# A change to a kernel

A Trainium2 kernel in raw Bass. Each change is traced through the code before it is run; then its result is given, and at the end why.

## The inputs

The reference program's inputs, by name, type and shape:

~~~text
x: float32 [16, 256, 128]
ctx_1024: float32 [16, 1601, 128]
L0_attn_Wq: float32 [128, 128]
L0_attn_bq: float32 [128]
L0_attn_Wk: float32 [128, 128]
L0_attn_bk: float32 [128]
L0_attn_Wv: float32 [128, 128]
L0_attn_bv: float32 [128]
L0_attn_Wo: float32 [128, 128]
L0_attn_bo: float32 [128]
L0_xattn_prefix_k: float32 [10, 128]
L0_xattn_prefix_v: float32 [10, 128]
L0_ffn_wg: float32 [64, 128]
L0_ffn_shared_w1: float32 [768, 128]
L0_ffn_shared_w2: float32 [128, 384]
L0_ffn_expert_w1: float32 [64, 768, 128]
L0_ffn_expert_w2: float32 [64, 128, 384]
~~~

## The kernel

This version passes the check below. Parts that the changes do not touch are left out, as marked.

~~~python
from contextlib import ExitStack
import numpy as np
import concourse.bass as bass
from concourse import mybir
F32 = mybir.dt.float32
BF16 = mybir.dt.bfloat16
I32 = mybir.dt.int32
ALU = mybir.AluOpType
ACT = mybir.ActivationFunctionType
AX = mybir.AxisListType
P = 128
BATCHES, SEQ, DIM = 16, 256, 128
TOKENS = BATCHES * SEQ
TILES = TOKENS // P
CTX, PREFIX = 1601, 10
KEYS = CTX + PREFIX
# ... lines 17 to 19 left out
EXPERTS, TOPK, CAP, FFN = 64, 8, 160, 384
FCH = FFN // P
SLOTS = EXPERTS * CAP
HALF = CAP // 2
SPARE = CAP
# ... lines 25 to 51 stand in the diff
def wait(eng, sem, value):
    if isinstance(value, int) and value <= 0:
        return
    eng.wait_ge(sem, value)
def wait_apart(eng, met, sem, value):
    if isinstance(value, int):
        return wait(eng, sem, value)
    value = eng.to_reg(value)
    eng.wait_ge(met, 1)
    eng.wait_ge(sem, value)
class Chain:
    def __init__(self, eng, sem, item, per):
        self.eng, self.sem, self.base, self.per, self.n = eng, sem, item * per, per, 0
    def __call__(self, instruction, met=None):
        instruction.then_inc(self.sem, 1)
        self.n += 1
        self.need(self.n, met)
    def mark(self, instruction):
        instruction.then_inc(self.sem, 1)
        self.n += 1
        return self.n
    def need(self, n, met=None):
        if met is not None:
            wait_apart(self.eng, met, self.sem, self.base + n)
        else:
            self.eng.wait_ge(self.sem, self.base + n)
    def end(self):
        assert self.n == self.per, (self.n, self.per)
def decoder_layer(nc, x, ctxT, ctxN, preT, preV, wqkvo, bcol, bo, wgT, sw, ew, cst, out):
# ... lines 81 to 83 left out
    with es:
        def sb(name, shape, dt=F32):
            return es.enter_context(nc.sbuf_tensor(name, shape, dt))
        def sem(name):
            return es.enter_context(nc.semaphore(name))
        X = sb("X", [P, TILES, DIM])
        x3T = sb("x3T", [P, TOKENS])
        C = sb("C", [P, C_END])
        ident = C[:, C_ID:C_ID + P]
        W = sb("W", [P, 6, DIM])
        bias = sb("bias", [P, 5])
# ... lines 95 to 127 stand in the diff
        q2T = sb("q2T", [P, 2, P])
        mx = sb("mx", [P, 2, 4])
# ... lines 130 to 136 left out
        vv3 = sb("vv3", [P, 2])
        vh3 = sb("vh3", [P, 2])
# ... lines 139 to 144 stand in the diff
        gsum = sb("gsum", [P, 2])
        top = sb("top", [P, 2, TOPK])
        left = sb("left", [P, 2, EXPERTS])
        tsum = sb("tsum", [P, 2])
        mask = sb("mask", [P, 2, EXPERTS], BF16)
        before = sb("before", [P, 2, EXPERTS], BF16)
# ... lines 151 to 161 left out
        er = sb("er", [HALF, STEP, 2, ROW])
        tok4 = sb("tok4", [HALF, STEP, 2])
        gate4 = sb("gate4", [HALF, STEP, 2])
        xeT = sb("xeT", [P, 2, CAP])
        sil4 = sb("sil4", [P, 2, FCH * CAP])
        g4 = sb("g4", [P, 2, FCH * CAP])
# ... lines 168 to 176 stand in the diff
        a_x = sem("a_x")
        a_stats = sem("a_stats")
        a_rstd = sem("a_rstd")
# ... lines 180 to 201 stand in the diff
        a_norm2 = sem("a_norm2")
        k_in = [sem("k_in0"), sem("k_in1")]
# ... lines 204 to 228 left out
        b_scat = [sem(f"b_scat{i}") for i in range(STEP)]
# ... lines 230 to 238 left out
        r_in = [sem(f"r_in{i}") for i in range(STEP)]
        e_xTp = sem("e_xTp")
        e_xT = sem("e_xT")
# ... lines 242 to 251 left out
        def tile_of(t):
            return X[:, bass.ds(t, 1), :].rearrange("p a c -> p (a c)")
# ... lines 254 to 269 stand in the diff
            def load_ctx(b, p, after):
                if after:
                    sp.wait_ge(b_sc, 4 * (b - 1))
                sp.dma_start(KT[:, p, 0:CTX], ctxT[b]).then_inc(k_in[p], 16)
                if after:
                    sp.wait_ge(b_pv, 2 * (b - 1))
# ... lines 276 to 303 left out
            ov = out[0:TOKENS, :].rearrange("(n p) c -> p n c", p=P)
            with sp.Fori(0, TOKENS // BANK // 2) as k:
                for p in range(2):
# ... lines 307 to 313 stand in the diff
                for i in range(STEP):
                    load_expert(k * STEP + i, i, True)
                    sp.wait_ge(e_xTp, (k - 1) * STEP + i + 1)
                    sp.wait_ge(e_row, (k - 1) * STEP + i + 1)
                    load_rows(k * STEP + i, i)
        @block.gpsimd
        def _(pool):
            last_slot, last_row = pool.to_reg(SLOTS - 1), pool.to_reg(TOKENS + SPARE - 1)
            pool.memset(ones[:, :], 1.0)
            pool.memset(mhalf[:, :], -0.5).then_inc(a_norm2, 1)
            pool.memset(before[:, :, :], 0.0).then_inc(s_poolc, 1)
            pool.memset(blank[:, :, :], 0.0).then_inc(s_poolc, 1)
            pool.wait_ge(s_poolc, 2)
# ... lines 327 to 357 stand in the diff
                    pool.indirect_dma_start(slots, bass.IndirectOffsetOnAxis(ap=idx[:, r, k:k + 1], axis=0),
                                            rows[:, r, :], None, bounds_check=last_slot, oob_is_err=False)\
                        .then_inc(b_scat[r], 16)
            def period(t, r, k, lo, hi):
# ... lines 362 to 368 stand in the diff
                wait_apart(pool, s_blank, e_y, e + 1)
                for h in range(2):
# ... lines 371 to 382 left out
            for p in range(2):
                pool.wait_ge(e_add[p], 32 * (EXPERTS // 2))
            pool.dma_start(out[0:TOKENS, :].rearrange("(p r) c -> p (r c)", p=P),
                           acc1[0:TOKENS, :].rearrange("(p r) c -> p (r c)", p=P),
                           accum_op=ALU.add, max_dma_last_dim=4096).then_inc(f_add, 16)
# ... lines 388 to 456 stand in the diff
                if lo <= 0 <= hi:
                    wait(pe, b_q2T, t + 1)
# ... lines 459 to 461 left out
                    for i in range(4):
                        c0, c1 = i * BANK, min(KEYS, (i + 1) * BANK)
                        last = mm(ps[:, i, 0:c1 - c0], q2T[:, p, :], KT[:, batch, c0:c1], start=True, stop=True)
                        if i % 2:
                            last.then_inc(b_sc, 1)
                def transposed(gr):
# ... lines 468 to 474 left out
                    for n in range(4 * gr, min(KCH, 4 * gr + 4)):
                        w = P if n < KCH - 1 else KLAST
                        last = tr(ps[0:w, 4 + gr % 2, (n % 4) * P:(n % 4 + 1) * P], pe2[:, o, n * P:n * P + w], ident)
# ... lines 478 to 508 left out
                if lo <= 2 <= hi:
                    wait(pe, b_x3n, t - 1)
                    wait(pe, b_rkd, t - 2)
                    tr(ps[:, 7, 0:P], rows[:, (r + 2) % STEP, 0:DIM], ident).then_inc(b_x3Tp, 1)
                if lo <= 1 <= hi:
                    wait(pe, b_pTd, 2 * t)
                    values(8, KCH).then_inc(b_pv, 1)
# ... lines 516 to 526 stand in the diff
                        pe.wait_ge(d_g, 3 * c - FCH + j + 1)
                    for bank, f, s in ((3 + j, FFN + j * P, d_gate), (j, j * P, d_up)):
                        mm(ps[:, bank, :], SW[:, f:f + P], x3T[:, bass.ds(c * BANK, BANK)],
                           start=True, stop=True).then_inc(s, 1)
            def down3(c, p):
# ... lines 532 to 534 left out
                for i in range(4):
                    for j in range(FCH):
                        last = mm(ps[:, 6 + p, i * P:(i + 1) * P], g3[:, p, j, i * P:(i + 1) * P],
                                  SW[:, 2 * FFN + j * DIM:2 * FFN + (j + 1) * DIM],
                                  start=(j == 0), stop=(j == FCH - 1))
                last.then_inc(d_y, 1)
            pe.wait_ge(b_x3T, TILES)
            pe.wait_ge(b_lexp, TILES)
            pe.wait_ge(b_rkd, TILES)
# ... lines 544 to 553 stand in the diff
                if lo <= 0 <= hi:
                    pe.wait_ge(e_xT, e + 1)
# ... lines 556 to 558 left out
                    for f0, bank in ((FFN, 3), (0, 1)):
                        for j in range(FCH):
# ... lines 561 to 566 stand in the diff
                        pe.wait_ge(e_yT, e - 1)
                    w = EWT[:, (i - 1) % STEP, 2 * FFN:]
                    for j in range(FCH):
                        last = mm(ps[:, 5, 0:CAP], w[:, j * DIM:(j + 1) * DIM], g4[:, 1 - p, j * CAP:(j + 1) * CAP],
                                  start=(j == 0), stop=(j == FCH - 1))
                    last.then_inc(e_yTp, 1)
                if lo <= 2 <= hi:
                    pe.wait_ge(e_yT, e - 1)
                    if not (isinstance(e, int) and e < 3):
                        pe.wait_ge(e_y, e - 2)
# ... lines 577 to 626 stand in the diff
                                   scale=rs2[:, bass.ds(t + 1, 1)]).then_inc(b_q2n, 1)
                if lo <= 1 <= hi:
                    for gr, s in ((0, b_pTa), (1, b_pTb)):
                        wait(act, b_pTp, 4 * (t - 1) + gr + 1)
                        wait(act, b_pv, t - 2)
                        act.activation(pT[:, o, gr * BANK:(gr + 1) * BANK], ps[:, 4 + gr, :], ACT.Copy).then_inc(s, 1)
                if lo <= 0 <= hi:
                    wait(act, b_max, t + 1)
                    wait(act, b_pTp, 4 * (t - 1))
                    act.activation(pe2[:, p, :], ps[:, 0:4, :].rearrange("p a b -> p (a b)")[:, 0:KEYS], ACT.Exp,
                                   bias=nmx[:, p:p + 1], accum_out=sm2[:, r:r + 1]).then_inc(b_exp, 1)
                if lo <= -1 <= hi:
                    wait(act, b_q2Tp, t + 2)
                    act.activation(q2T[:, o, :], ps[:, 4, 0:P], ACT.Copy).then_inc(b_q2T, 1)
                if lo <= 2 <= hi:
# ... lines 642 to 649 stand in the diff
                    if not (isinstance(c, int) and c == 0):
                        act.wait_ge(d_g, 3 * c - FCH + j + 1)
# ... lines 652 to 655 left out
            def step(e, i, k, lo, hi):
                p = i % 2
# ... lines 658 to 752 stand in the diff
                x3, rt, sl, mc = Chain(dve, c_x3, t - 2, 12), Chain(dve, c_rt, t - 3, 5), \
                    Chain(dve, c_sl, t - 3, 2), Chain(dve, c_mx, t, 2)
                row2, row3 = (r + 2) % STEP, (r + 1) % STEP
# ... lines 756 to 815 left out
                if third:
                    rt.need(n_sum)
                    dve.reciprocal(tsum[:, o:o + 1], tsum[:, o:o + 1]).then_inc(b_wsum, 1)
# ... lines 819 to 825 stand in the diff
                    wait(dve, b_wsum, t - 2)
                    dve.tensor_scalar(rows[:, row3, DIM:DIM + EXPERTS], gt[:, o, :], tsum[:, o:o + 1], None, ALU.mult)
# ... lines 828 to 859 left out
                if last:
                    wait(dve, b_pTp, 4 * (t - 1) + 4)
                    dve.tensor_copy(pT[0:KLAST, o, 3 * BANK:3 * BANK + P], ps[0:KLAST, 5, 0:P]).then_inc(b_pTd, 1)
# ... lines 863 to 869 stand in the diff
                    dve.wait_ge(d_up, 3 * c + j + 1)
                    if not (isinstance(c, int) and c < 2):
                        dve.wait_ge(d_y, c - 1)
                    dve.tensor_tensor(g3[:, p, j, :], sil3[:, j, :], ps[:, j, :], ALU.mult).then_inc(d_g, 1)
# ... lines 874 to 882 left out
            def two3(k):
                for p in range(2):
                    mul3(2 * k + p, p)
                    c = 2 * k + p - 1
                    dve.wait_ge(d_y, c + 1)
                    wait(dve, d_st[1 - p], 16 * (k - 1 + p))
                    dve.tensor_tensor(o3[:, 1 - p, :, :].rearrange("p a c -> p (a c)"), ps[:, 7 - p, :],
                                      X[:, bass.ds(4 * c, 4), :].rearrange("p a c -> p (a c)"), ALU.add)\
                        .then_inc(d_o, 1)
# ... lines 892 to 895 left out
            def step(e, i, k, lo, hi):
                p = i % 2
                if lo <= 0 <= hi:
                    dve.wait_ge(e_sil, e + 1)
                    dve.wait_ge(e_h, 2 * e + 2)
                    if not (isinstance(e, int) and e < 2):
                        dve.wait_ge(e_yTp, e - 1)
                    dve.tensor_tensor(g4[:, p, :], sil4[:, p, :], ps[:, 1 + p, 0:FCH * CAP], ALU.mult).then_inc(e_g, 1)
                if lo <= 2 <= hi:
                    i2 = (i + 2) % STEP
                    dve.wait_ge(e_yp, e - 1)
                    dve.wait_ge(e_row, e - 1)
                    gate = gate4[:, i2, :].unsqueeze(2).to_broadcast([HALF, 2, DIM])
                    dve.tensor_tensor(yr[:, i2, :, :], ps[0:HALF, 6, 0:2 * DIM].rearrange("p (h c) -> p h c", h=2),
                                      gate, ALU.mult).then_inc(e_y, 1)
                if lo <= 0 <= hi:
                    if not (isinstance(e, int) and e < STEP):
                        dve.wait_ge(e_add[p], 32 * (2 * k + i // 2 - 1))
                    dve.wait_ge(r_in[i], 16 * (k + 1))
# ... lines 915 to 939 stand in the diff
    import concourse.bacc as bacc
# ... lines 941 to 948 left out
        return lay(np.concatenate([a, b], axis=-1))
# ... lines 950 to 952 left out
    bq, bk, bv, bo = (np.asarray(w) for w in (L0_attn_bq, L0_attn_bk, L0_attn_bv, L0_attn_bo))
# ... lines 954 to 973 left out
~~~

## The check

Each version is built for the chip and then run in the instruction-level simulator with its race detector on. The run must end, and the outputs must be finite and agree with the reference within bounds. A version can fail by a data race, a semaphore race, a deadlock, NaN or inf, wrong values, a read of memory that it has not written, or a refusal by the build. The simulator fills memory that was never written with NaN and refuses most reads of bytes that still belong to an earlier tile. The race detector takes semaphore waits and drains, with what follows from them, as order. Queue order serves between TensorE's matmuls and transposes, except in the row-tile case below; on another engine it does not order a compute instruction's write after an earlier compute instruction's read, whatever the distance. It also counts as data races, when nothing orders them, two engines on one PSUM bank and 32-partition quadrant, reads included; two matmuls from different row tiles of one tiling mode into one bank and quadrant; and two Pool instructions in which different Q7 cores both read or both write the same 16 partitions, the cores being counted from each operand's start partition. A wait on an engine's compute instruction covers its earlier compute instructions. Most reads of SBUF or PSUM bytes last written under another tensor's name are refused, padding included.

## Change 1, to the kernel above

~~~diff
--- before.py
+++ after.py
@@ -25,27 +25,26 @@
 ZROWS = 76
 ROW = DIM + EXPERTS + 1
 EPS = 1e-5
-GROUP = 4
 STEP = 4
 BANK = 512
 CHOSEN = 16384
 FLOAT_EPS = float(np.finfo(np.float32).eps)
 FAR = 1.0e6
 EW = 2 * FFN + FCH * DIM
-C_ID, C_COS, C_SIN, C_MASK = 0, 128, 384, 640
-C_TRI, C_BASE, C_END = 1024, 1152, 1216
+C_ID, C_MASK, C_TRI, C_BASE = 0, P, 2 * P, 3 * P
+C_COS = C_BASE + EXPERTS
+C_SIN = C_COS + 2 * SEQ
+C_END = C_SIN + 2 * SEQ
 def constants():
     c = np.zeros((P, C_END), np.float32)
     c[:, C_ID:C_ID + P] = np.eye(P)
     inv = (1.0 / np.float32(10000.0) ** (np.arange(0, DIM, 2, dtype=np.float32) / np.float32(DIM))).astype(np.float32)
     ang = np.repeat(np.arange(SEQ, dtype=np.float32)[:, None] * inv[None, :], 2, axis=-1)
     sign = np.where(np.arange(DIM) % 2 == 0, -1.0, 1.0).astype(np.float32)
-    c[:, C_COS:C_COS + SEQ] = np.cos(ang).T
-    c[:, C_SIN:C_SIN + SEQ] = np.sin(ang).T * sign[:, None]
-    q = np.arange(P)[:, None]
-    far = np.float32(-1e30)
-    c[:, C_MASK:C_MASK + P] = np.where(np.arange(P)[None] <= q, 0, far)
-    c[:, C_MASK + 2 * P:C_MASK + 3 * P] = c[:, C_MASK:C_MASK + P]
+    for w, scale in enumerate((np.float32(DIM) ** -0.5, 1.0)):
+        c[:, C_COS + w * SEQ:C_COS + (w + 1) * SEQ] = np.cos(ang).T * scale
+        c[:, C_SIN + w * SEQ:C_SIN + (w + 1) * SEQ] = np.sin(ang).T * sign[:, None] * scale
+    c[:, C_MASK:C_MASK + P] = np.where(np.arange(P)[None] <= np.arange(P)[:, None], 0, np.float32(-1e30))
     c[:, C_TRI:C_TRI + P] = np.arange(P)[:, None] < np.arange(P)[None]
     c[:, C_BASE:C_BASE + EXPERTS] = np.arange(EXPERTS) * CAP + 1
     return c
@@ -95,33 +94,35 @@
         bo_all = sb("bo_all", [P, DIM])
         WG = sb("WG", [P, EXPERTS])
         SW = sb("SW", [P, EW])
-        mhalf = sb("mhalf", [P, 2 * GROUP])
+        mhalf = sb("mhalf", [P, 2 * STEP])
         tri = sb("tri", [P, P], BF16)
         ones = sb("ones", [P, P], BF16)
-        turn = sb("turn", [P, 1], BF16)
         chosen = sb("chosen", [P, P], BF16)
-        st1 = sb("st1", [P, 2 * GROUP, 6])
-        mv1 = sb("mv1", [P, 2 * GROUP, 2])
-        rs1 = sb("rs1", [P, 2 * GROUP])
-        vv1 = sb("vv1", [P, 2 * GROUP])
-        xn = sb("xn", [P, 2 * GROUP, DIM])
-        xnT = sb("xnT", [P, GROUP, SEQ])
+        maskb = sb("maskb", [P, P], BF16)
+        identb = sb("identb", [P, P], BF16)
+        st1 = sb("st1", [P, 4, 6])
+        mv1 = sb("mv1", [P, 4, 2])
+        rs1 = sb("rs1", [P, 4])
+        vv1 = sb("vv1", [P, 4])
+        bv_all = sb("bv_all", [P, P])
+        xn = sb("xn", [P, 4, DIM])
+        xnT = sb("xnT", [P, 2, SEQ])
         rc = sb("rc", [P, 2, 2 * SEQ])
         rsn = sb("rsn", [P, 2, 2 * SEQ])
-        qk = sb("qk", [P, GROUP, 2 * SEQ])
-        v1 = sb("v1", [P, GROUP, SEQ])
-        pr = sb("pr", [P, GROUP, 3 * P])
-        nm1 = sb("nm1", [P, GROUP, 2])
-        sm1 = sb("sm1", [P, GROUP, 2])
-        ri1 = sb("ri1", [P, GROUP, 2])
-        prT = sb("prT", [P, GROUP, 3 * P])
-        oT = sb("oT", [P, GROUP, SEQ])
+        qk = sb("qk", [P, 2, 2 * SEQ])
+        v1 = sb("v1", [P, STEP, SEQ])
+        pr = sb("pr", [P, 2, 3 * P])
+        nm1 = sb("nm1", [P, 2, 2])
+        sm1 = sb("sm1", [P, STEP, 2])
+        ri1 = sb("ri1", [P, STEP, 2])
+        prT = sb("prT", [P, 2, 3 * P])
+        oT = sb("oT", [P, 2, SEQ])
         KT = sb("KT", [P, 2, KEYS])
         V = sb("V", [P, 2, KCH, DIM])
-        st2 = sb("st2", [P, 2 * GROUP, 6])
-        mv2 = sb("mv2", [P, 2 * GROUP, 2])
-        vv2 = sb("vv2", [P, 2 * GROUP])
-        ms2 = sb("ms2", [P, 2 * GROUP])
+        st2 = sb("st2", [P, 2 * STEP, 6])
+        mv2 = sb("mv2", [P, 2 * STEP, 2])
+        vv2 = sb("vv2", [P, 2 * STEP])
+        ms2 = sb("ms2", [P, 2 * STEP])
         rs2 = sb("rs2", [P, TILES])
         nm2 = sb("nm2", [P, TILES])
         q2n = sb("q2n", [P, 2, DIM])
@@ -139,6 +140,7 @@
         ra3 = sb("ra3", [P, 2])
         rs3 = sb("rs3", [P, 2])
         rows = sb("rows", [P, STEP, ROW])
+        tok0 = sb("tok0", [P, STEP], I32)
         x3s = sb("x3s", [P, 2, P])
         nlm = sb("nlm", [P, 2])
         gt = sb("gt", [P, 2, EXPERTS])
@@ -168,9 +170,14 @@
         yT = sb("yT", [P, 2, CAP])
         yr = sb("yr", [HALF, STEP, 2, DIM])
         ps = es.enter_context(nc.psum_tensor("ps", [P, 8, BANK], F32))
-        s_const = sem("s_const")
+        s_x0 = sem("s_x0")
+        s_x1 = sem("s_x1")
+        s_attn = sem("s_attn")
+        s_ffn = sem("s_ffn")
+        s_bvw = sem("s_bvw")
         s_kvfix = sem("s_kvfix")
         s_blank = sem("s_blank")
+        s_tok0 = sem("s_tok0")
         s_fill = sem("s_fill")
         s_ready = sem("s_ready")
         s_poolc = sem("s_poolc")
@@ -180,22 +187,22 @@
         a_xn = sem("a_xn")
         a_xnTp = sem("a_xnTp")
         a_xnT = sem("a_xnT")
-        a_qkv = sem("a_qkv")
+        a_qkp = sem("a_qkp")
+        a_vp = sem("a_vp")
         a_rope = sem("a_rope")
         a_qk = sem("a_qk")
         a_v = sem("a_v")
         a_sc = sem("a_sc")
         a_max = sem("a_max")
         a_exp = sem("a_exp")
-        a_prob = sem("a_prob")
+        a_ri = sem("a_ri")
         a_prTp = sem("a_prTp")
         a_prT = sem("a_prT")
         a_oTp = sem("a_oTp")
         a_oT = sem("a_oT")
         a_outp = sem("a_outp")
         a_x1 = sem("a_x1")
-        a_c1, a_c2, a_c3, a_c4 = sem("a_c1"), sem("a_c2"), sem("a_c3"), sem("a_c4")
-        a_turn = sem("a_turn")
+        a_c1, a_c2 = sem("a_c1"), sem("a_c2")
         a_stats2 = sem("a_stats2")
         a_neg2 = sem("a_neg2")
         a_rstd2 = sem("a_rstd2")
@@ -254,16 +261,16 @@
         block = es.enter_context(nc.Block())
         @block.sync
         def _(sp):
-            half = TILES // 2
             xt = x.rearrange("(n p) c -> p n c", p=P)
-            sp.dma_start(X[:, 0:8, :], xt[:, 0:8, :]).then_inc(s_const, 16)
-            sp.dma_start(C[:, :], cst).then_inc(s_const, 16)
-            sp.dma_start(W[:, :, :], wqkvo).then_inc(s_const, 16)
-            sp.dma_start(bias[:, :], bcol).then_inc(s_const, 16)
-            sp.dma_start(bo_all[:, :], bo.to_broadcast([P, DIM])).then_inc(s_const, 16)
-            sp.dma_start(X[:, 8:TILES, :], xt[:, 8:TILES, :]).then_inc(s_const, 16)
-            sp.dma_start(WG[:, :], wgT).then_inc(s_const, 16)
-            sp.dma_start(SW[:, :], sw).then_inc(s_const, 16)
+            first = 2 * STEP
+            sp.dma_start(X[:, 0:first, :], xt[:, 0:first, :]).then_inc(s_x0, 16)
+            sp.dma_start(C[:, :], cst).then_inc(s_attn, 16)
+            sp.dma_start(W[:, :, :], wqkvo).then_inc(s_attn, 16)
+            sp.dma_start(bias[:, :], bcol).then_inc(s_attn, 16)
+            sp.dma_start(bo_all[:, :], bo.to_broadcast([P, DIM])).then_inc(s_attn, 16)
+            sp.dma_start(X[:, first:TILES, :], xt[:, first:TILES, :]).then_inc(s_x1, 16)
+            sp.dma_start(WG[:, :], wgT).then_inc(s_ffn, 16)
+            sp.dma_start(SW[:, :], sw).then_inc(s_ffn, 16)
             for p in range(2):
                 sp.dma_start(KT[:, p, CTX:KEYS], preT).then_inc(s_kvfix, 16)
                 sp.dma_start(V[CLAST:KLAST, p, KCH - 1, :], preV).then_inc(s_kvfix, 16)
@@ -307,7 +314,7 @@
                     sp.wait_ge(d_o, 2 * k + p + 1)
                     sp.dma_start(ov[:, bass.ds(8 * k + 4 * p, 4), :], o3[:, p, :, :]).then_inc(d_st[p], 16)
             for i in range(STEP):
-                sp.wait_ge(b_scat[i], 16 * TOPK * TILES // STEP)
+                sp.wait_ge(b_scat[i], 16 * (TOPK * TILES // STEP + 1))
             for i in range(STEP):
                 load_rows(i, i)
             with sp.Fori(1, EXPERTS // STEP) as k:
@@ -327,31 +334,37 @@
             pool.iota(blank[:, :, ROW - 1:ROW].bitcast(I32), pattern=[[HALF, 2], [0, 1]], base=TOKENS,
                       channel_multiplier=1).then_inc(s_blank, 1)
             for i in range(STEP):
-                pool.iota(rows[:, i, ROW - 1:ROW].bitcast(I32), pattern=[[0, 1]], base=P * (i - STEP),
-                          channel_multiplier=1).then_inc(s_poolc, 1)
-            pool.wait_ge(s_const, 8 * 16)
-            with pool.Fori(0, BATCHES // GROUP) as g:
-                for j in range(GROUP):
-                    b = g * GROUP + j
-                    pool.wait_ge(a_stats, b + 1)
-                    pool.tensor_tensor(rs1[:, 2 * j:2 * j + 2], vv1[:, 2 * j:2 * j + 2], mhalf[:, 0:2], ALU.pow)\
-                        .then_inc(a_rstd, 1)
-                for j in range(GROUP):
-                    b = g * GROUP + j
-                    pool.wait_ge(a_xn, b + 1)
-                    xb = X[:, bass.ds(2 * b, 2), :]
+                pool.iota(tok0[:, i:i + 1], pattern=[[0, 1]], base=P * (i - STEP),
+                          channel_multiplier=1).then_inc(s_tok0, 1)
+            pool.wait_ge(s_tok0, STEP)
+            for i in range(STEP):
+                pool.dma_start(rows[:, i, ROW - 1:ROW].bitcast(I32), tok0[:, i:i + 1]).then_inc(b_scat[i], 16)
+            def period(b, r, k, lo, hi):
+                if lo <= -2:
+                    n = 2 * (r % 2)
+                    pool.wait_ge(a_stats, b + 3)
+                    pool.tensor_tensor(rs1[:, n:n + 2], vv1[:, n:n + 2], mhalf[:, 0:2], ALU.pow).then_inc(a_rstd, 1)
+                if lo <= -1 <= hi:
+                    if isinstance(b, int) and b == -1:
+                        pool.wait_ge(s_bvw, 3)
+                    pool.wait_ge(a_xn, b + 2)
+                    xb = X[:, bass.ds(2 * (b + 1), 2), :]
                     pool.tensor_tensor(xb, xb, bo_all[:, :].unsqueeze(1).to_broadcast([P, 2, DIM]), ALU.add)\
                         .then_inc(a_x, 1)
-                    pool.wait_ge(a_rope, b + 1)
-                    pool.tensor_tensor(qk[:, j, :], rc[:, j % 2, :], rsn[:, j % 2, :], ALU.add).then_inc(a_qk, 1)
-                wait_apart(pool, s_blank, a_stats2, GROUP * (g + 1))
-                pool.tensor_scalar(ms2[:, :], mv2[:, :, 0], -1.0, None, ALU.mult).then_inc(a_neg2, 1)
-                rs = rs2[:, bass.ds(2 * GROUP * g, 2 * GROUP)]
-                pool.tensor_tensor(rs, vv2[:, :], mhalf[:, :], ALU.pow).then_inc(a_rstd2, 1)
-                pool.wait_ge(a_neg2, g + 1)
-                pool.wait_ge(a_rstd2, g + 1)
-                pool.tensor_tensor(nm2[:, bass.ds(2 * GROUP * g, 2 * GROUP)], ms2[:, :], rs, ALU.mult)\
-                    .then_inc(a_norm2, 1)
+                if lo <= 0 <= hi:
+                    pool.wait_ge(a_rope, 2 * b + 2)
+                    wait(pool, a_sc, b - 1)
+                    pool.tensor_tensor(qk[:, r % 2, :], rc[:, r % 2, :], rsn[:, r % 2, :], ALU.add).then_inc(a_qk, 1)
+                if r == STEP - 1 and lo <= 4 <= hi:
+                    wait_apart(pool, s_blank, a_stats2, b - 3)
+                    pool.tensor_scalar(ms2[:, :], mv2[:, :, 0], -1.0, None, ALU.mult).then_inc(a_neg2, 1)
+                    rs = rs2[:, bass.ds(2 * (b - 7), 2 * STEP)]
+                    pool.tensor_tensor(rs, vv2[:, :], mhalf[:, :], ALU.pow).then_inc(a_rstd2, 1)
+                    pool.wait_ge(a_neg2, k)
+                    pool.wait_ge(a_rstd2, k)
+                    pool.tensor_tensor(nm2[:, bass.ds(2 * (b - 7), 2 * STEP)], ms2[:, :], rs, ALU.mult)\
+                        .then_inc(a_norm2, 1)
+            periods(pool, period, BATCHES, 2, 4)
             def scatter(t, r, ks):
                 wait_apart(pool, s_blank, b_idx, t + 1)
                 for k in ks:
@@ -362,7 +375,7 @@
                 if lo <= 3 <= hi:
                     scatter(t - 3, (r + 1) % STEP, range(TOPK))
             pool.wait_ge(s_fill, 64)
-            periods(pool, period)
+            periods(pool, period, TILES, 1, 3)
             def add(e, i, k):
                 if not (isinstance(e, int) and e < 2):
                     pool.wait_ge(e_add[i % 2], 32 * (2 * k + i // 2))
@@ -388,69 +401,67 @@
             pool.wait_ge(f_add, 16)
         @block.tensor
         def _(pe):
-            pe.wait_ge(s_const, 8 * 16)
+            pe.wait_ge(s_attn, 4 * 16)
             mm, tr = pe.matmul, pe.transpose
-            with pe.Fori(0, BATCHES // GROUP) as g:
-                for j in range(GROUP):
-                    b = g * GROUP + j
-                    pe.wait_ge(a_xn, b + 1)
-                    if j < 2:
-                        if j == 0:
-                            pe.wait_ge(a_turn, g + 1)
-                    else:
-                        pe.wait_ge(a_xnT, b - 1)
-                    tr(ps[:, j % 2, 0:P], xn[:, 2 * j, :], ident)
-                    tr(ps[:, j % 2, P:2 * P], xn[:, 2 * j + 1, :], ident).then_inc(a_xnTp, 1)
-                for j in range(GROUP):
-                    b = g * GROUP + j
+            pe.wait_ge(s_bvw, 1)
+            mm(ps[:, 6, 0:DIM], bv_all[:, :], W[:, 5, :], start=True, stop=True).then_inc(s_bvw, 1)
+            pe.wait_ge(s_ready, 1)
+            def period(b, r, k, lo, hi):
+                p, o = r % 2, 1 - r % 2
+                if isinstance(b, int) and b == 0:
+                    pe.wait_ge(s_bvw, 3)
+                if lo <= 0 <= hi:
                     pe.wait_ge(a_xnT, b + 1)
-                    if j >= 2:
-                        pe.wait_ge(a_rope, b - 1)
-                        pe.wait_ge(a_v, b - 1)
-                    for w, (bank, col) in enumerate([(2, 0), (4, 0), (2, SEQ), (4, SEQ)]):
-                        mm(ps[:, bank + j % 2, col:col + SEQ], W[:, w, :], xnT[:, j, :], start=True, stop=True)
+                    wait(pe, a_rope, 2 * b)
+                    for w in range(2):
+                        for i in range(2):
+                            last = mm(ps[:, w, i * SEQ:(i + 1) * SEQ], W[:, 2 * w + i, :], xnT[:, p, :],
+                                      start=True, stop=True)
+                        last.then_inc(a_qkp, 1)
+                    wait(pe, a_v, b)
                     for i in range(2):
-                        last = mm(ps[:, 6 + j % 2, i * P:(i + 1) * P], xnT[:, j, i * P:(i + 1) * P], W[:, 4, :],
+                        last = mm(ps[:, 2, i * P:(i + 1) * P], xnT[:, p, i * P:(i + 1) * P], W[:, 4, :],
                                   start=True, stop=True)
-                    last.then_inc(a_qkv, 1)
-                for j in range(GROUP):
-                    b = g * GROUP + j
-                    pe.wait_ge(a_qk, b + 1)
-                    if j == 0:
-                        pe.wait_ge(a_rope, b + GROUP)
-                    if j >= 2:
-                        pe.wait_ge(a_max, b - 1)
-                    mm(ps[:, 2 + j % 2, 0:P], qk[:, j, 0:P], qk[:, j, SEQ:SEQ + P], start=True, stop=True)
-                    mm(ps[:, 2 + j % 2, P:3 * P], qk[:, j, P:2 * P], qk[:, j, SEQ:2 * SEQ], start=True,
-                       stop=True).then_inc(a_sc, 1)
-                for j in range(GROUP):
-                    b = g * GROUP + j
-                    pe.wait_ge(a_prob, b + 1)
-                    if j >= 2:
-                        pe.wait_ge(a_prT, b - 1)
+                    last.then_inc(a_vp, 1)
+                if lo <= -1 <= hi:
+                    pe.wait_ge(a_xn, b + 2)
+                    wait(pe, a_xnT, b + 1)
+                    for i in range(2):
+                        last = tr(ps[:, 7, i * P:(i + 1) * P], xn[:, 2 * o + i, :], ident)
+                    last.then_inc(a_xnTp, 1)
+                if lo <= 1 <= hi:
+                    pe.wait_ge(a_qk, b)
+                    wait(pe, a_exp, b - 1)
+                    for q0, c0, width in ((0, 0, P), (P, P, SEQ)):
+                        mm(ps[:, 3, c0:c0 + width], qk[:, o, q0:q0 + P], qk[:, o, SEQ:SEQ + width],
+                           start=True, stop=False)
+                        last = mm(ps[:, 3, c0 + q0:c0 + q0 + P], identb[:, :], maskb[:, :], start=False, stop=True)
+                    last.then_inc(a_sc, 1)
+                if lo <= 2 <= hi:
+                    pe.wait_ge(a_exp, b - 1)
+                    wait(pe, a_prT, b - 2)
                     for i in range(3):
-                        last = tr(ps[:, 4 + j % 2, i * P:(i + 1) * P], pr[:, j, i * P:(i + 1) * P], ident)
+                        last = tr(ps[:, 4, i * P:(i + 1) * P], pr[:, p, i * P:(i + 1) * P], ident)
                     last.then_inc(a_prTp, 1)
-                for j in range(GROUP):
-                    b = g * GROUP + j
-                    pe.wait_ge(a_prT, b + 1)
-                    if j == 0:
-                        pe.wait_ge(a_v, b + GROUP)
-                    if j >= 2:
-                        pe.wait_ge(a_oT, b - 1)
-                    o = ps[:, 6 + j % 2, :]
-                    mm(o[:, 0:SEQ], v1[:, j, 0:P], prT[:, j, 0:SEQ], start=True, stop=False)
-                    mm(o[:, P:SEQ], v1[:, j, P:SEQ], prT[:, j, SEQ:3 * P], start=False, stop=True).then_inc(a_oTp, 1)
-                for j in range(GROUP):
-                    b = g * GROUP + j
-                    pe.wait_ge(a_oT, b + 1)
-                    if j >= 2:
-                        pe.wait_ge(a_x1, b - 1)
+                if lo <= 3 <= hi:
+                    pe.wait_ge(a_prT, b - 2)
+                    pe.wait_ge(a_v, b - 2)
+                    wait(pe, a_oT, b - 3)
+                    v = v1[:, (r + 1) % STEP, :]
+                    mm(ps[:, 5, 0:SEQ], v[:, 0:P], prT[:, o, 0:SEQ], start=True, stop=False)
+                    mm(ps[:, 5, P:SEQ], v[:, P:SEQ], prT[:, o, SEQ:3 * P], start=False, stop=True).then_inc(a_oTp, 1)
+                if lo <= 4 <= hi:
+                    pe.wait_ge(a_oT, b - 3)
+                    if isinstance(b, int):
+                        wait(pe, a_x1, b - 4)
                     for i in range(2):
-                        last = mm(ps[:, j % 2, i * P:(i + 1) * P], oT[:, j, i * P:(i + 1) * P], W[:, 5, :],
+                        last = mm(ps[:, 6, i * P:(i + 1) * P], oT[:, p, i * P:(i + 1) * P], W[:, 5, :],
                                   start=True, stop=True)
                     last.then_inc(a_outp, 1)
+            periods(pe, period, BATCHES, 2, 4)
             def period(t, r, k, lo, hi):
+                if isinstance(t, int) and t == 1:
+                    pe.wait_ge(a_x1, BATCHES)
                 p = r % 2
                 o = 1 - p
                 batch = (r // 2) % 2
@@ -516,11 +527,14 @@
                 if lo <= 2 <= hi:
                     wait(pe, b_x3T, t - 1)
                     mm(ps[:, 7, 0:EXPERTS], x3s[:, p, :], WG[:, :], start=True, stop=True).then_inc(b_lg, 1)
-            pe.wait_ge(a_x1, BATCHES)
+            for used in (a_v, a_exp, a_prT):
+                pe.wait_ge(used, BATCHES)
+            pe.wait_ge(a_rope, 2 * BATCHES)
             pe.wait_ge(s_kvfix, 64)
-            pe.wait_ge(s_ready, 1)
+            pe.wait_ge(s_ffn, 2 * 16)
             pe.wait_ge(s_poolc, 2)
-            periods(pe, period)
+            pe.wait_ge(s_ready, 2)
+            periods(pe, period, TILES, 1, 3)
             def up3(c, p):
                 for j in range(FCH):
                     if not (isinstance(c, int) and c == 0):
@@ -544,10 +558,13 @@
             up3(0, 0)
             up3(1, 1)
             down3(0, 0)
-            with pe.Fori(1, TOKENS // BANK // 2) as k:
+            def two3(k):
                 for p in range(2):
                     up3(2 * k + p, p)
                     down3(2 * k + p - 1, 1 - p)
+            two3(1)
+            with pe.Fori(2, TOKENS // BANK // 2) as k:
+                two3(k)
             down3(TOKENS // BANK - 1, 1)
             def step(e, i, k, lo, hi):
                 p = i % 2
@@ -561,6 +578,14 @@
                             last = mm(ps[:, bank + p, j * CAP:(j + 1) * CAP], EWT[:, i, f0 + j * P:f0 + (j + 1) * P],
                                       xeT[:, p, :], start=True, stop=True)
                         last.then_inc(e_h, 1)
+                if lo <= -1 <= hi:
+                    i1 = (i + 1) % STEP
+                    pe.wait_ge(r_in[i1], 16 * (k + 1 + (i + 1) // STEP))
+                    if not (isinstance(e, int) and e < 0):
+                        pe.wait_ge(e_xT, e + 1)
+                    for h in range(2):
+                        last = tr(ps[:, 0, h * HALF:(h + 1) * HALF], er[:, i1, h, 0:DIM], ident[0:HALF, 0:HALF])
+                    last.then_inc(e_xTp, 1)
                 if lo <= 1 <= hi:
                     pe.wait_ge(e_g, e)
                     if not (isinstance(e, int) and e < 2):
@@ -577,50 +602,39 @@
                     for h in range(2):
                         last = tr(ps[0:HALF, 6, h * P:(h + 1) * P], yT[:, p, h * HALF:(h + 1) * HALF], ident)
                     last.then_inc(e_yp, 1)
-                if lo <= -1 <= hi:
-                    i1 = (i + 1) % STEP
-                    pe.wait_ge(r_in[i1], 16 * (k + 1 + (i + 1) // STEP))
-                    if not (isinstance(e, int) and e < 0):
-                        pe.wait_ge(e_xT, e + 1)
-                    for h in range(2):
-                        last = tr(ps[:, 0, h * HALF:(h + 1) * HALF], er[:, i1, h, 0:DIM], ident[0:HALF, 0:HALF])
-                    last.then_inc(e_xTp, 1)
             pe.wait_ge(d_o, TOKENS // BANK)
-            steps(pe, step)
+            periods(pe, step, EXPERTS, 1, 2)
         @block.scalar
         def _(act):
-            act.wait_ge(s_const, 8 * 16)
-            with act.Fori(0, BATCHES // GROUP) as g:
-                for j in range(GROUP):
-                    b = g * GROUP + j
-                    act.wait_ge(a_xnTp, b + 1)
-                    act.activation(xnT[:, j, :], ps[:, j % 2, 0:SEQ], ACT.Copy).then_inc(a_xnT, 1)
-                for j in range(GROUP):
-                    b = g * GROUP + j
-                    act.wait_ge(a_qkv, b + 1)
-                    act.activation(v1[:, j, :], ps[:, 6 + j % 2, 0:SEQ], ACT.Copy).then_inc(a_v, 1)
-                for j in range(GROUP):
-                    b = g * GROUP + j
-                    act.wait_ge(a_max, b + 1)
+            def period(b, r, k, lo, hi):
+                p, o = r % 2, 1 - r % 2
+                if lo <= 0 <= hi:
+                    act.wait_ge(a_vp, b + 1)
+                    act.activation(v1[:, r, :], ps[:, 2, 0:SEQ], ACT.Copy).then_inc(a_v, 1)
+                if lo <= -1 <= hi:
+                    act.wait_ge(a_xnTp, b + 2)
+                    act.activation(xnT[:, o, :], ps[:, 7, 0:SEQ], ACT.Copy).then_inc(a_xnT, 1)
+                if lo <= 2 <= hi:
+                    act.wait_ge(a_prTp, b - 1)
+                    act.activation(prT[:, p, :], ps[:, 4, 0:3 * P], ACT.Copy).then_inc(a_prT, 1)
+                if lo <= 1 <= hi:
+                    act.wait_ge(a_max, b)
                     for i, (c0, c1) in enumerate(((0, P), (P, 3 * P))):
-                        last = act.activation(pr[:, j, c0:c1], pr[:, j, c0:c1], ACT.Exp, bias=nm1[:, j, i:i + 1],
-                                              accum_out=sm1[:, j, i:i + 1])
+                        last = act.activation(pr[:, o, c0:c1], ps[:, 3, c0:c1], ACT.Exp, bias=nm1[:, o, i:i + 1],
+                                              accum_out=sm1[:, (r - 1) % STEP, i:i + 1])
                     last.then_inc(a_exp, 1)
-                for j in range(GROUP):
-                    b = g * GROUP + j
-                    act.wait_ge(a_prTp, b + 1)
-                    act.activation(prT[:, j, :], ps[:, 4 + j % 2, 0:3 * P], ACT.Copy).then_inc(a_prT, 1)
-                for j in range(GROUP):
-                    b = g * GROUP + j
-                    act.wait_ge(a_oTp, b + 1)
-                    act.activation(oT[:, j, :], ps[:, 6 + j % 2, 0:SEQ], ACT.Identity, bias=bias[:, 4:5])\
-                        .then_inc(a_oT, 1)
+                if lo <= 3 <= hi:
+                    act.wait_ge(a_oTp, b - 2)
+                    act.activation(oT[:, o, :], ps[:, 5, 0:SEQ], ACT.Copy).then_inc(a_oT, 1)
+            periods(act, period, BATCHES, 2, 4)
             def period(t, r, k, lo, hi):
                 p, o = r % 2, 1 - r % 2
                 if lo <= 3 <= hi:
                     wait(act, b_lmax, t - 2)
                     act.activation(gt[:, o, :], ps[:, 7, 0:EXPERTS], ACT.Exp, bias=nlm[:, o:o + 1],
                                    accum_out=gsum[:, o:o + 1]).then_inc(b_lexp, 1)
+                if isinstance(t, int) and t in (-1, STEP - 1):
+                    act.wait_ge(a_norm2, 2 if t < 0 else BATCHES // STEP + 1)
                 if lo <= -1 <= hi:
                     wait(act, b_q2Tp, t)
                     act.activation(q2n[:, o, :], tile_of(t + 1), ACT.Identity, bias=nm2[:, bass.ds(t + 1, 1)],
@@ -642,8 +656,7 @@
                     wait(act, b_x3Tp, t - 1)
                     act.activation(x3s[:, p, :], ps[:, 7, 0:P], ACT.Copy)
                     act.activation(x3T[:, bass.ds((t - 2) * P, P)], ps[:, 7, 0:P], ACT.Copy).then_inc(b_x3T, 1)
-            act.wait_ge(a_norm2, BATCHES // GROUP + 1)
-            periods(act, period)
+            periods(act, period, TILES, 1, 3)
             def silu3(c):
                 for j in range(FCH):
                     act.wait_ge(d_gate, 3 * c + j + 1)
@@ -658,95 +671,99 @@
                 if lo <= 0 <= hi:
                     act.wait_ge(e_h, 2 * e + 1)
                     act.activation(sil4[:, p, :], ps[:, 3 + p, 0:FCH * CAP], ACT.Silu).then_inc(e_sil, 1)
+                if lo <= -1 <= hi:
+                    act.wait_ge(e_xTp, e + 2)
+                    act.activation(xeT[:, 1 - p, :], ps[:, 0, 0:CAP], ACT.Copy).then_inc(e_xT, 1)
                 if lo <= 1 <= hi:
                     act.wait_ge(e_yTp, e)
                     if not (isinstance(e, int) and e < 3):
                         act.wait_ge(e_yp, e - 2)
                     act.activation(yT[:, 1 - p, :], ps[:, 5, 0:CAP], ACT.Copy).then_inc(e_yT, 1)
-                if lo <= -1 <= hi:
-                    act.wait_ge(e_xTp, e + 2)
-                    act.activation(xeT[:, 1 - p, :], ps[:, 0, 0:CAP], ACT.Copy).then_inc(e_xT, 1)
-            steps(act, step)
+            periods(act, step, EXPERTS, 1, 2)
         @block.vector
         def _(dve):
-            dve.wait_ge(s_const, 8 * 16)
-            dve.tensor_copy(tri[:, :], C[:, C_TRI:C_TRI + P])
-            dve.tensor_scalar(chosen[:, :], ident, float(CHOSEN), None, ALU.mult).then_inc(s_ready, 1)
-            dve.wait_ge(s_poolc, 2 + STEP)
-            dve.tensor_copy(turn[:, :], ones[:, 0:1]).then_inc(a_turn, 1)
-            with dve.Fori(0, BATCHES // GROUP) as g:
-                for j in range(GROUP):
-                    b = g * GROUP + j
-                    ch = Chain(dve, a_c1, b, 2)
+            def period(b, r, k, lo, hi):
+                p, o = r % 2, 1 - r % 2
+                ln1, ln2 = Chain(dve, a_c1, b + 2, 2), Chain(dve, a_c2, b - 4, 2)
+                if isinstance(b, int) and b == 0:
+                    dve.tensor_copy(tri[:, :], C[:, C_TRI:C_TRI + P])
+                    dve.tensor_scalar(chosen[:, :], ident, float(CHOSEN), None, ALU.mult).then_inc(s_ready, 1)
+                if lo <= -1 <= hi:
+                    dve.wait_ge(a_rstd, b + 2)
+                    wait(dve, a_xnTp, b)
                     for i in range(2):
-                        last = dve.bn_stats(st1[:, 2 * j + i, :], tile_of(2 * b + i))
-                    ch(last, s_ready)
+                        n = 2 * o + i
+                        last = dve.tensor_scalar(xn[:, n, :], tile_of(2 * (b + 1) + i), mv1[:, n, 0:1],
+                                                 rs1[:, n:n + 1], ALU.subtract, ALU.mult)
+                    last.then_inc(a_xn, 1)
+                if lo <= -2:
+                    if isinstance(b, int) and b == STEP - 2:
+                        dve.wait_ge(s_x1, 16)
                     for i in range(2):
-                        last = dve.bn_aggr(mv1[:, 2 * j + i, :], st1[:, 2 * j + i, :])
-                    ch(last)
-                    ch.end()
-                    dve.tensor_scalar(vv1[:, 2 * j:2 * j + 2], mv1[:, 2 * j:2 * j + 2, 1], EPS, None, ALU.add)\
+                        last = dve.bn_stats(st1[:, 2 * p + i, :], tile_of(2 * (b + 2) + i))
+                    n_st1 = ln1.mark(last)
+                def rotated(w):
+                    cols = slice(w * SEQ, (w + 1) * SEQ)
+                    dve.wait_ge(a_qkp, 2 * b + w + 1)
+                    if w == 0:
+                        wait(dve, a_qk, b - 1)
+                    for i, (dst, tab) in enumerate(((rc, C_COS), (rsn, C_SIN))):
+                        last = dve.scalar_tensor_tensor(dst[:, p, cols], ps[:, w, i * SEQ:(i + 1) * SEQ],
+                                                        bias[:, 2 * w + i:2 * w + i + 1],
+                                                        C[:, tab + w * SEQ:tab + (w + 1) * SEQ], ALU.add, ALU.mult)
+                    last.then_inc(a_rope, 1)
+                if lo <= 0 <= hi:
+                    rotated(0)
+                if lo <= -2:
+                    ln1.need(n_st1, s_x0)
+                    for i in range(2):
+                        last = dve.bn_aggr(mv1[:, 2 * p + i, :], st1[:, 2 * p + i, :])
+                    n_mv1 = ln1.mark(last)
+                if lo <= 0 <= hi:
+                    rotated(1)
+                if lo <= -2:
+                    ln1.need(n_mv1)
+                    dve.tensor_scalar(vv1[:, 2 * p:2 * p + 2], mv1[:, 2 * p:2 * p + 2, 1], EPS, None, ALU.add)\
                         .then_inc(a_stats, 1)
-                for j in range(GROUP):
-                    b = g * GROUP + j
-                    dve.wait_ge(a_rstd, b + 1)
+                if isinstance(b, int) and b == -2:
+                    dve.wait_ge(s_attn, 4 * 16)
+                    dve.tensor_copy(bv_all[:, :], bias[:, 4:5].to_broadcast([P, P])).then_inc(s_bvw, 1)
+                    dve.tensor_copy(maskb[:, :], C[:, C_MASK:C_MASK + P])
+                    dve.tensor_copy(identb[:, :], ident).then_inc(s_ready, 1)
+                    dve.wait_ge(s_bvw, 2)
+                    dve.tensor_tensor(bo_all[:, :], bo_all[:, :], ps[:, 6, 0:DIM], ALU.add).then_inc(s_bvw, 1)
+                if lo <= 1 <= hi:
+                    dve.wait_ge(a_sc, b)
+                    wait(dve, a_exp, b - 2)
+                    dve.tensor_reduce(nm1[:, o, 0:1], ps[:, 3, 0:P], AX.X, ALU.max, negate=True)
+                    dve.tensor_reduce(nm1[:, o, 1:2], ps[:, 3, P:3 * P], AX.X, ALU.max, negate=True)\
+                        .then_inc(a_max, 1)
+                if lo <= 2 <= hi:
+                    dve.wait_ge(a_exp, b - 1)
+                    dve.reciprocal(ri1[:, (r + 2) % STEP, :], sm1[:, (r + 2) % STEP, :]).then_inc(a_ri, 1)
+                if lo <= 4 <= hi:
+                    if r == 0:
+                        dve.wait_ge(a_norm2, k)
+                    dve.wait_ge(a_outp, b - 3)
+                    dve.wait_ge(a_x, b - 3)
+                    dve.wait_ge(a_ri, b - 3)
                     for i in range(2):
-                        n = 2 * j + i
-                        last = dve.tensor_scalar(xn[:, n, :], tile_of(2 * b + i),
-                                                 mv1[:, n, 0:1], rs1[:, n:n + 1], ALU.subtract, ALU.mult)
-                    last.then_inc(a_xn, 1)
-                for j in range(GROUP):
-                    b = g * GROUP + j
-                    dve.wait_ge(a_qkv, b + 1)
-                    if j >= 2:
-                        dve.wait_ge(a_qk, b - 1)
-                    for w in range(2):
-                        cols = slice(w * SEQ, (w + 1) * SEQ)
-                        dve.scalar_tensor_tensor(rc[:, j % 2, cols], ps[:, 2 + j % 2, cols], bias[:, 2 * w:2 * w + 1],
-                                                 C[:, C_COS:C_COS + SEQ], ALU.add, ALU.mult)
-                        last = dve.scalar_tensor_tensor(rsn[:, j % 2, cols], ps[:, 4 + j % 2, cols],
-                                                        bias[:, 2 * w + 1:2 * w + 2], C[:, C_SIN:C_SIN + SEQ],
-                                                        ALU.add, ALU.mult)
-                    last.then_inc(a_rope, 1)
-                for j in range(GROUP):
-                    b = g * GROUP + j
-                    dve.wait_ge(a_sc, b + 1)
-                    ch = Chain(dve, a_c2, b, 1)
-                    ch(dve.scalar_tensor_tensor(pr[:, j, :], ps[:, 2 + j % 2, 0:3 * P], float(DIM) ** -0.5,
-                                                C[:, C_MASK:C_MASK + 3 * P], ALU.mult, ALU.add))
-                    ch.end()
-                    dve.tensor_reduce(nm1[:, j, 0:1], pr[:, j, 0:P], AX.X, ALU.max, negate=True)
-                    dve.tensor_reduce(nm1[:, j, 1:2], pr[:, j, P:3 * P], AX.X, ALU.max, negate=True).then_inc(a_max, 1)
-                for j in range(GROUP):
-                    b = g * GROUP + j
-                    dve.wait_ge(a_exp, b + 1)
-                    ch = Chain(dve, a_c3, b, 1)
-                    ch(dve.reciprocal(ri1[:, j, :], sm1[:, j, :]))
-                    ch.end()
-                    dve.tensor_scalar(pr[:, j, 0:P], pr[:, j, 0:P], ri1[:, j, 0:1], None, ALU.mult)
-                    dve.tensor_scalar(pr[:, j, P:3 * P], pr[:, j, P:3 * P], ri1[:, j, 1:2], None, ALU.mult)\
-                        .then_inc(a_prob, 1)
-                for j in range(GROUP):
-                    b = g * GROUP + j
-                    dve.wait_ge(a_outp, b + 1)
-                    dve.wait_ge(a_x, b + 1)
-                    xb = X[:, bass.ds(2 * b, 2), :].rearrange("p a c -> p (a c)")
-                    dve.tensor_tensor(xb, ps[:, j % 2, 0:SEQ], xb, ALU.add).then_inc(a_x1, 1)
-                    if j == 0:
-                        wait_apart(dve, s_ready, a_norm2, g + 1)
-                    wait_apart(dve, s_ready, a_x1, b + 1)
-                    ch = Chain(dve, a_c4, b, 4)
+                        xb = tile_of(2 * (b - 4) + i)
+                        last = dve.scalar_tensor_tensor(xb, ps[:, 6, i * P:(i + 1) * P], ri1[:, r, i:i + 1], xb,
+                                                        ALU.mult, ALU.add)
+                    last.then_inc(a_x1, 1)
+                    wait_apart(dve, s_x0, a_x1, b - 3)
                     for i in range(2):
-                        n = ch.mark(dve.bn_stats(st2[:, 2 * j + i, :], X[:, bass.ds(2 * b + i, 1), :]
-                                                 .rearrange("p a c -> p (a c)")))
+                        last = dve.bn_stats(st2[:, 2 * r + i, :], tile_of(2 * (b - 4) + i))
+                    ln2(last, s_x0)
                     for i in range(2):
-                        ch.need(n - 1 + i, s_ready)
-                        ch.mark(dve.bn_aggr(mv2[:, 2 * j + i, :], st2[:, 2 * j + i, :]))
-                    ch.need(4)
-                    ch.end()
-                    dve.tensor_scalar(vv2[:, 2 * j:2 * j + 2], mv2[:, 2 * j:2 * j + 2, 1], EPS, None, ALU.add)\
+                        last = dve.bn_aggr(mv2[:, 2 * r + i, :], st2[:, 2 * r + i, :])
+                    ln2(last)
+                    dve.tensor_scalar(vv2[:, 2 * r:2 * r + 2], mv2[:, 2 * r:2 * r + 2, 1], EPS, None, ALU.add)\
                         .then_inc(a_stats2, 1)
-                dve.tensor_copy(turn[:, :], ones[:, 0:1]).then_inc(a_turn, 1)
+            dve.wait_ge(s_x0, 16)
+            dve.wait_ge(s_poolc, 2)
+            periods(dve, period, BATCHES, 2, 4)
             def period(t, r, k, lo, hi):
                 p, o = r % 2, 1 - r % 2
                 now, last, prev, third = lo <= 0 <= hi, lo <= 1 <= hi, lo <= 2 <= hi, lo <= 3 <= hi
@@ -819,7 +836,7 @@
                 if prev:
                     x3.need(x3.n)
                     newton_a()
-                    wait(dve, b_scat[row2], 16 * TOPK * (k if r >= 2 else k - 1))
+                    wait(dve, b_scat[row2], 16 * (TOPK * (k if r >= 2 else k - 1) + 1))
                     tok = rows[:, row2, ROW - 1:ROW].bitcast(I32)
                     dve.tensor_scalar(tok, tok, float(STEP * P), None, ALU.add)
                 if third:
@@ -863,7 +880,7 @@
                 if third:
                     sl.need(n_slot)
                     dve.tensor_scalar(idx[:, row3, :], slot8[:, :], -1.0 - CHOSEN, None, ALU.add).then_inc(b_idx, 1)
-            periods(dve, period)
+            periods(dve, period, TILES, 1, 3)
             def mul3(c, p):
                 for j in range(FCH):
                     dve.wait_ge(d_sil, 3 * c + j + 1)
@@ -915,25 +932,17 @@
                     dve.tensor_copy(tok4[:, i, :], er[:, i, :, ROW - 1])
                     dve.tensor_copy(gate4[:, i, :], er[:, i, :, bass.ds(e + DIM, 1)].rearrange("p h a -> p (h a)"))\
                         .then_inc(e_row, 1)
-            steps(dve, step)
-def periods(eng, period):
-    period(-1, STEP - 1, -1, -1, -1)
-    for t in range(STEP):
-        period(t, t, 0, -1, t)
-    with eng.Fori(1, TILES // STEP - 1) as k:
+            periods(dve, step, EXPERTS, 1, 2)
+def periods(eng, period, items, ahead, behind):
+    def bounds(t):
+        return max(-ahead, t - items + 1), min(t, behind)
+    for t in range(-ahead, STEP):
+        period(t, t % STEP, t // STEP, *bounds(t))
+    with eng.Fori(1, items // STEP - 1) as k:
         for r in range(STEP):
-            period(k * STEP + r, r, k, -1, 4)
-    for t in range(TILES - STEP, TILES + 4):
-        period(t, t % STEP, t // STEP, -1 if t < TILES - 1 else t - TILES + 1, 4)
-def steps(eng, step):
-    step(-1, STEP - 1, -1, -1, -1)
-    for e in range(STEP):
-        step(e, e, 0, -1, e)
-    with eng.Fori(1, EXPERTS // STEP - 1) as k:
-        for i in range(STEP):
-            step(k * STEP + i, i, k, -1, 2)
-    for e in range(EXPERTS - STEP, EXPERTS + 2):
-        step(e, e % STEP, e // STEP, -1 if e < EXPERTS - 1 else e - EXPERTS + 1, 2)
+            period(k * STEP + r, r, k, -ahead, behind)
+    for t in range(items - STEP, items + behind):
+        period(t, t % STEP, t // STEP, *bounds(t))
 def kernel(x, ctx_1024, L0_attn_Wq, L0_attn_bq, L0_attn_Wk, L0_attn_bk, L0_attn_Wv, L0_attn_bv, L0_attn_Wo,
            L0_attn_bo, L0_xattn_prefix_k, L0_xattn_prefix_v, L0_ffn_wg, L0_ffn_shared_w1, L0_ffn_shared_w2,
            L0_ffn_expert_w1, L0_ffn_expert_w2):
~~~

### Trace

1. Hunks in order.
 - Constants: table offsets move; cos and sin are kept twice, the q copy scaled by DIM^-0.5. C_END = 448+512+512 = 1472.
 - Buffers: attention buffers become 2 or 4 slots; `bv_all`, `maskb`, `identb`, `tok0` are new; `turn` goes.
 - Semaphores: `s_const` splits into `s_x0`, `s_x1`, `s_attn`, `s_ffn`; `s_bvw`, `s_tok0`, `a_qkp`, `a_vp`, `a_ri` are new.
 - SP: loads use the new names; the final `b_scat` wait gains 16.
 - Pool: token numbers go through `tok0` and a DMA; attention becomes `period`.
 - PE, ACT, DVE: attention is pipelined over banks 0-7; the mask is added by matmul; normalisation moves after Wo; the -1 expert stage moves earlier on PE and ACT.
 - `periods` takes items, ahead and behind, and replaces `steps`.

2. `periods` for 16, 2, 4: b = -2..3 unrolled, `Fori(1, 3)` gives 4..11, then 12..19. Bounds: b=-2 (-2,-2); b=0 (-2,0); b=14 (-1,4); b=19 (4,4). For 32, 1, 3 the end is t=34, bounds (3,3). Experts: -1..65. Every stage sees each item once.

3. Values. Bank w holds W[2w] and W[2w+1], matched by `bias[:, 2 * w + i]` and `C[:, tab + w * SEQ...]`. Mask: the first block adds `maskb` at 0:128. The second starts at 128:384, then adds at c0+q0 = 256:384, its diagonal block. The second `start=True` clears bits over bank 3, but the first group is finished by then. By the Trainium skill's PSUM page clearing touches bits, not data, so its sums stay. The bf16 identity times -1e30 is finite and the other entries are 0. The bias bv passes through as bv·Wo added to `bo_all`, valid because the probabilities sum to 1; `ri1[:, r, i:i+1]` scales query rows after Wo.

4. Start-up. DVE waits `s_x0` 16, and at b=-2 `s_attn` 64; it writes `bv_all` (`s_bvw` 1), `maskb`, `identb` (`s_ready` 1). PE waits `s_attn` 64 and `s_bvw` 1, then its matmul into bank 6 gives 2. DVE adds it and gives 3. Pool waits 3 at b=-1 before using `bo_all`; PE waits 3 at b=0. Each count has one possible producer in a chain. `tri` and `chosen` raise `s_ready` to 2, and PE waits 2 before cross attention. Tiles 8 up are first read at b=2, after `dve.wait_ge(s_x1, 16)`.

5. Does DVE overwrite `mv1[p]` at period b while its own `xn` of period b-1 still reads it? Queue order does not serve there. `bn_aggr` follows `rotated(0)`, which waits `a_qkp` 2b+1. PE reached that after `a_xnT` b+1, ACT after `a_xnTp` b+1, PE after `a_xn` b+1, which is that very `xn`. At b=0: `a_qkp` 1 implies `a_xn` 1. At b=-2 and -1 the slots are fresh. `vv1` is safe through `a_rstd` b+2, `rs1` through `a_stats` b+3, `st1` through the `a_c1` wait.

6. Bank 6 in the loop: `if isinstance(b, int): wait(pe, a_x1, b - 4)` leaves b=4..11 with no direct wait. Batch b-5 was read by DVE in period b-1. In the same PE period, `pe.wait_ge(a_xn, b + 2)` waits on DVE's first work of period b, later than that read; a wait on a compute instruction covers its engine's earlier compute instructions. At 14..19, where stage -1 is absent, b is an int and the wait exists.

7. Other PSUM reuse.
 - Banks 0 and 1: `a_rope` 2b. Bank 2: `a_v` b. Bank 7: `a_xnT` b+1.
 - Bank 3: DVE reduces, ACT exponentiates after `a_max`, PE returns after `a_exp` b-1.
 - Bank 4: `a_prT` b-2. Bank 5: `a_oT` b-3.
 No two engines share a bank unordered.

8. SBUF slots.
 - `xnT[o]`: ACT first waits `a_vp` b+1, past the reader of batch b-1.
 - `v1[r]`: its reader, batch b-4, is in PE period b-1, before `a_vp` b+1.
 - `pr[o]`: ACT stage 2 comes first and waits `a_prTp` b-1.
 - `prT[p]`: the same wait covers PE's batch b-4 in period b-1.
 - `rc`: `a_qk` b-1. `qk`: `a_sc` b-1. `nm1`: `a_exp` b-2.
 - `sm1`: batch b-1 uses (r-1)%4, and `a_max` b covers the reciprocal of period b-3.
 - `ri1`: slot (b-2)%4 was last read in period b-2, where DVE waited `a_x1`.

9. Second norm. Pool acts at b=7, 11, 15, 19 with k=1..4 and `a_stats2` 4, 8, 12, 16; `rs2` starts at 0, 8, 16, 24. At b=8 DVE waits `a_norm2` 2 before reusing `mv2` and `vv2`; at b=4 the memset's 1 suffices. `ms2` is rewritten at b=11 after `a_stats2` 8, which lies behind that wait. ACT waits 2 at t=-1 (tiles 0-7 ready) and 5 at t=3, before tile 4.

10. Do the engines close a cycle? Pool b=0 needs `a_stats` 3 from DVE b=0, which needs `a_qkp` 2 from PE b=0, which needs `a_xnT` 1 from ACT b=-1. DVE b=0 also needs `a_rstd` 2, from Pool b=-1. In a middle period DVE b needs `a_sc` b, from PE b after `a_qk` b, given by Pool b-1, and `a_exp` b-1 from ACT b-1. In stage 4 `a_outp` b-3 needs `a_oT` b-3 from ACT b-1. Each dependency goes to an earlier period or an earlier point, so it ends.

11. Handover to cross attention. PE waits `a_v`, `a_exp`, `a_prT` 16 and `a_rope` 32; earlier it waited `a_oT` 16 and `a_xnT` 16. Bank 6 alone remains with DVE until `a_x1` 16, awaited at the top of t=1. The stages printed for t=-1 and 0 show banks 0-4 only. Some lines of that body, among them the target of `values`, are left out.

12. Token column. Four iotas give `s_tok0` 4; Pool waits, then each DMA adds 16 to its `b_scat`. DVE at t=2 reads row 0 after 16·(0+1); at t=4, k=1, row 2 after 16; at t=8 row 2 after 16·9. SP ends at 16·65 = 1 + 8·8 transfers. Whether an unprinted line waits on `b_scat` is not visible.

13. Removed waits. ACT no longer reads `bias`; its inputs arrive by engine semaphores. Pool's `mhalf` precedes `s_poolc` 2, and its X rows come through `a_xn`. WG and SW are read by PE after `s_ffn` 32. `met` as `s_x0` is already 16.

14. Experts. PE stage -1 still waits `r_in` and `e_xT` e+1. ACT's `xeT[1-p]` write follows `e_xTp` e+2, past PE's stage 0 of e-1. `yT` keeps `e_yp` e-2, bank 5 keeps `e_yT` e-1. ACT's step e needs PE's -1 before its stage 1, and PE issues in that order. `two3(1)` then 2 and 3 cover chunks 2..7. Buffers shrink overall.

15. No fault was found. The riskiest access is bank 6 in the loop without its own wait; `pe.wait_ge(a_xn, b + 2)` closes it. Next is `mv1`, closed by `a_qkp`. The remaining doubt lies in left-out lines of cross attention and in routing sensitivity. Forecast: it should pass.

Verdict before the run: it passes the check (chance of passing: 80 in 100).

### Result

The version passed the check.

## Why change 1 passed

A near version produced NaN or inf:

~~~text
NonfiniteError: tok0 has 128 nan elements, 100%
~~~

From that version to this one:

~~~diff
--- before.py
+++ after.py
@@ -141,5 +141,5 @@
         rs3 = sb("rs3", [P, 2])
         rows = sb("rows", [P, STEP, ROW])
-        tok0 = sb("tok0", [P, STEP])
+        tok0 = sb("tok0", [P, STEP], I32)
         x3s = sb("x3s", [P, 2, P])
         nlm = sb("nlm", [P, 2])
@@ -335,9 +335,9 @@
                       channel_multiplier=1).then_inc(s_blank, 1)
             for i in range(STEP):
-                pool.iota(tok0[:, i:i + 1].bitcast(I32), pattern=[[0, 1]], base=P * (i - STEP),
+                pool.iota(tok0[:, i:i + 1], pattern=[[0, 1]], base=P * (i - STEP),
                           channel_multiplier=1).then_inc(s_tok0, 1)
             pool.wait_ge(s_tok0, STEP)
             for i in range(STEP):
-                pool.dma_start(rows[:, i, ROW - 1:ROW], tok0[:, i:i + 1]).then_inc(b_scat[i], 16)
+                pool.dma_start(rows[:, i, ROW - 1:ROW].bitcast(I32), tok0[:, i:i + 1]).then_inc(b_scat[i], 16)
             def period(b, r, k, lo, hi):
                 if lo <= -2:
~~~

The fragile place is the new route for the token numbers. `base=P * (i - STEP)` with `channel_multiplier=1` gives -512 to -1 over the four columns. Each is an int32 whose top bits are all ones, so its 32 bits read as float32 are NaN.

What keeps this right is that no float view touches them before they become non-negative. `tok0` is declared with `I32`, the copy writes `rows[:, i, ROW - 1:ROW].bitcast(I32)`, and DVE adds `float(STEP * P)`, 512, through `.bitcast(I32)`, giving 0 to 511.

The near version declared `tok0` as float32, wrote it through a bitcast and copied it without one. Its message, "tok0 has 128 nan elements, 100%", fits one `[P, 1]` column, negative in all 128 partitions. The copy from `tok0` is likely the read that raised it; the message names no instruction. The rule comes from the message, applied to the code's types: the simulator can refuse NaN in a buffer when it is read as float. In the earlier kernel, iota wrote straight into `rows` through an I32 view, without this copy. A same-type copy should move the same bytes on a chip (not run).

The pipelined attention holds by waits such as `pe.wait_ge(a_xn, b + 2)` for bank 6.

The trace in hindsight. The forecast was right. Steps 5 to 10 decided it, closing slot and bank reuse with waits that recount correctly.

Step 6 is false in "At 14..19, where stage -1 is absent": `bounds(14)` is (-1, 4), as step 2 itself says, so stage -1 is absent only at 15..19. The integer-`b` wait exists from 12 to 19, so its conclusion stands.

Step 12 counts `s_tok0` 4 and the `b_scat` values 16, 16·9 and 16·65 correctly, but never asks how negative integers read under the type of the view that reads them, the point on which the near version failed.

Step 11, and the `b_scat` doubt in step 12, touch left-out lines; the pass settles both for the simulator only.

To carry over. When integers kept as raw bits get a new staging buffer and copy, check the declared type and view at each read, and whether any value, such as a negative int32, is NaN when taken as float32.
